# A change to a kernel

A Trainium2 kernel in Tile. Each change is traced through the code before it is run; then its result is given, and at the end why.

## The inputs

From the reference program:

~~~python
kernel_name = 'mk_flamingo_gated_d4_seqx_r8_5355d6'
~~~

The reference program's inputs, by name, type and shape:

~~~text
x: float32 [2, 256, 512]
ctx_4096: float32 [2, 512, 512]
g_xattn: float32 [4]
g_ffn: float32 [4]
L0_xattn_Wq: float32 [512, 4096]
L0_xattn_Wk: float32 [512, 512]
L0_xattn_Wv: float32 [512, 512]
L0_xattn_Wo: float32 [4096, 512]
L0_ffn_W_org: float32 [512, 512]
L0_ffn_lora_down: float32 [8, 512, 64]
L0_ffn_lora_up: float32 [8, 64, 512]
L0_ffn_lora_keys: float32 [8, 128]
L0_ffn_Wq: float32 [128, 512]
L1_xattn_Wq: float32 [1536, 512]
L1_xattn_Wk: float32 [384, 512]
L1_xattn_Wv: float32 [384, 512]
L1_xattn_Wo: float32 [512, 1536]
L1_ffn_route_w: float32 [8, 512]
L1_ffn_A: float32 [8, 16, 512]
L1_ffn_Bw: float32 [8, 512, 16]
L2_xattn_Wq: float32 [512, 512]
L2_xattn_Wk: float32 [512, 128]
L2_xattn_Wv: float32 [512, 128]
L2_xattn_Wo: float32 [512, 512]
L2_ffn_gate_w: float32 [1376, 512]
L2_ffn_up_w: float32 [1376, 512]
L2_ffn_down_w: float32 [512, 1376]
L2_ffn_gate_a: float32 [16, 512]
L2_ffn_gate_b: float32 [1376, 16]
L2_ffn_up_a: float32 [16, 512]
L2_ffn_up_b: float32 [1376, 16]
L2_ffn_down_a: float32 [16, 1376]
L2_ffn_down_b: float32 [512, 16]
L3_xattn_x1_scale: float32 [1]
L3_xattn_x1_zp: float32 [1]
L3_xattn_x2_scale: float32 [1]
L3_xattn_x2_zp: float32 [1]
L3_ffn_w_gate: float32 [1376, 512]
L3_ffn_w_up: float32 [1376, 512]
L3_ffn_w_down: float32 [512, 1376]
~~~

## The kernel

This version passes the check below. Parts that the changes do not touch are left out, as marked.

~~~python
from contextlib import ExitStack
import concourse.bass as bass
import concourse.tile as tile
from concourse import mybir
from concourse.masks import make_identity
from concourse._compat import with_exitstack
FP = mybir.dt.float32
FR = mybir.dt.float32r
BF = mybir.dt.bfloat16
F16 = mybir.dt.float16
F8 = mybir.dt.float8e4
I32 = mybir.dt.int32
AF = mybir.ActivationFunctionType
ALU = mybir.AluOpType
AX = mybir.AxisListType
PSUM = bass.MemoryType.PSUM
DRAM = bass.MemoryType.DRAM
T = 512
D = 512
KC = 4
EPS = 1e-5
MAGIC = 12582912.0
KB = 256
FRA = 100
FRB = 20
HB = 48
FPA = 28
NH = 1376
ORDER = ()
HC = [(i * 128, min(128, NH - i * 128)) for i in range(11)]
class State:
    pass
def f(ap):
    return ap.bitcast(FP) if ap.dtype == FR else ap
def shaped(ap, dims):
    if len(dims) == 1:
        return ap
    if len(dims) == 2:
        return ap.rearrange("p (a b) -> p a b", b=dims[1])
    return ap.rearrange("p (a b c) -> p a b c", b=dims[1], c=dims[2])
def prod(dims):
    n = 1
    for d in dims:
        n *= d
    return n
class Mem:
    def __init__(self, s):
        self.s = s
    def fr(self, kb, *dims, p=128):
        n, o = prod(dims), int(kb * KB)
        if kb < FRA:
            assert o + n <= FRA * KB
            t = self.s.fra
        else:
            o -= FRA * KB
            assert o + n <= FRB * KB
            t = self.s.frb
        return shaped(t[:p, o:o + n], dims)
    def fp(self, kb, *dims, p=128, dt=FP):
        n, o = prod(dims), int(kb * KB)
        if dt == BF:
            t, o = self.s.fpa.bitcast(BF), 2 * o
        else:
            t = self.s.fpa if dt == FP else self.s.fpa.bitcast(dt)
        return shaped(t[:p, o:o + n], dims)
    def h16(self, kb, *dims, p=128):
        o = int(kb * 512)
        assert o + prod(dims) <= HB * 512
        return shaped(self.s.half[:p, o:o + prod(dims)], dims)
    def hl(self, kb, *dims, p=128):
        n = prod(dims) / KB
        return [self.fr(kb, *dims, p=p), self.fr(kb + n, *dims, p=p)]
class Ring:
    def __init__(self, offs):
        self.offs, self.i = list(offs), 0
    def next(self):
        o = self.offs[self.i % len(self.offs)]
        self.i += 1
        return o
def split(nc, raw, hi, lo, hi_eng="act", lo_eng="dve"):
    if hi_eng == "act":
        ins = nc.scalar.copy(hi, raw)
    elif hi_eng == "dve":
        ins = nc.vector.tensor_copy(hi, raw)
    else:
        ins = nc.gpsimd.tensor_scalar(hi, raw, 1.0, 1.0, ALU.mult, ALU.mult)
    if lo_eng == "dve":
        nc.vector.tensor_sub(lo, raw, f(hi))
    else:
        nc.gpsimd.tensor_sub(lo, raw, f(hi))
    return ins
def evac(nc, ps, hi, lo, scale=1.0):
    nc.scalar.activation(hi, ps, AF.Copy, scale=scale)
    if isinstance(scale, float) and scale == 1.0:
        nc.vector.tensor_sub(lo, ps, f(hi))
    else:
        nc.vector.scalar_tensor_tensor(lo, ps, scale, f(hi), ALU.mult, ALU.subtract)
def mm3(nc, ps, a, b, start, stop):
    nc.tensor.matmul(ps, a[0], b[0], start=start, stop=False)
    nc.tensor.matmul(ps, a[0], b[1], start=False, stop=False)
    return nc.tensor.matmul(ps, a[1], b[0], start=False, stop=stop)
def after(s, ins, dma):
    if dma is None:
        return
    info = mybir.DependencyInfo(mybir.DependencyClass.NoSync, mybir.DependencyReason.SCHED_ONLY)
    s.tc.add_manual_dep(ins.ins, dma.ins.name, info, reason="bank held until the load lands")
class InOrder:
    def __init__(self, s, engine):
        self.s, self.engine, self.on, self.last = s, engine, False, None
    def __getattr__(self, name):
        def call(*a, **k):
            ins = getattr(self.engine, name)(*a, **k)
            if self.on:
                after(self.s, ins, self.last)
            self.last = ins
            return ins
        return call
class Core:
    def __init__(self, s, nc):
        self.nc = nc
        self.tensor, self.vector, self.scalar, self.gpsimd, self.sync = (
            InOrder(s, e) for e in (nc.tensor, nc.vector, nc.scalar, nc.gpsimd, nc.sync))
    def order(self, *names):
        for n in ("tensor", "vector", "scalar", "gpsimd", "sync"):
            e = getattr(self, n)
            e.on, e.last = n in names, None
def pm(s, name, *dims, dt=FP):
    return s.pm.tile([128] + list(dims), dt, tag="m", name=name)
def small(s, tag, n=1, group="w"):
    w = 8 if n <= 8 else 16
    bufs = {"w8": 28, "w16": 8, "q16": 6}[f"{group}{w}"]
    return s.small.tile([128, w], FP, tag=f"{group}{w}", name=tag, bufs=bufs)[:, :n]
def load_split(s, dram, hi, lo, hi_eng="act", lo_eng="dve", ring=None, behind=None):
    raw = s.m.fp((ring or s.raw).next(), *hi.shape[1:], p=hi.shape[0])
    s.nc.sync.dma_start(raw, dram)
    after(s, split(s.nc, raw, hi, lo, hi_eng, lo_eng), behind)
def ln_rs(s, tb, n=1):
# ... lines 138 to 151 left out
def layernorm(s, tb, outs):
    m, rs = ln_rs(s, tb, len(outs))
    for t, out in enumerate(outs):
        s.nc.vector.tensor_scalar(out, s.x[:, tb + t, :], m[:, t:t + 1], rs[:, t:t + 1], ALU.subtract, ALU.mult)
def ln_stats(s, b, slots=None):
    s.xns[b] = [s.m.fp(o, D) for o in slots or (s.xn.next(), s.xn.next())]
    layernorm(s, 2 * b, s.xns[b])
def ln_t(s, b, sums=None):
    nc = s.nc
    for t, xn in enumerate(s.xns.pop(b)):
        tb = 2 * b + t
        ps = pm(s, "lnT", KC, 128)
        for kc in range(KC):
            nc.tensor.transpose(ps[:, kc, :], xn[:, kc * 128:(kc + 1) * 128], s.ident)
        hi, lo = (z[:, :, tb * 128:(tb + 1) * 128] for z in s.xT)
        if sums is None:
# ... lines 168 to 172 left out
def add_x(s, tb, ps, g):
    with s.tc.high_priority(offset=200):
        s.nc.vector.scalar_tensor_tensor(s.x[:, tb, :], ps, g, s.x[:, tb, :], ALU.mult, ALU.add)
def setup(ctx, tc, x_d, gx_d, gf_d, ctxT_d, ctx_d):
# ... lines 177 to 180 left out
    const = ctx.enter_context(tc.tile_pool(name="const", bufs=1))
    s.const = const
    s.small = ctx.enter_context(tc.tile_pool(name="small", bufs=4))
    s.dram = ctx.enter_context(tc.tile_pool(name="scratch", bufs=1, space=DRAM))
    s.pm = ctx.enter_context(tc.tile_pool(name="pm", bufs=4, space=PSUM))
    s.psS = ctx.enter_context(tc.tile_pool(name="psS", bufs=2, space=PSUM))
    s.x = const.tile([128, 4, D], FP, name="x")
    s.fra = const.tile([128, FRA * KB], FR, name="fra")
    s.fpa = const.tile([128, FPA * KB], FP, name="fpa")
    s.frb_pool = tc.tile_pool(name="frb", bufs=1)
    pool = s.frb_pool.__enter__()
    s.frb = pool.tile([128, FRB * KB], FR, name="frb")
    s.half = pool.tile([128, HB * 512], F16, name="half")
# ... lines 194 to 198 left out
    s.ident = const.tile([128, 128], FP, name="ident")
    make_identity(nc, s.ident)
    nc = s.nc
    s.cmax2, s.cmax, s.hmax = (const.tile([128] + d, FP, name=f"cmax{i}") for i, d in enumerate(([2, KC], [KC], [KC])))
    s.identb = const.tile([128, 128], BF, name="identb")
    nc.vector.tensor_copy(s.identb, s.ident)
    s.nhalf = const.tile([128, 2], FP, name="nhalf")
    nc.gpsimd.memset(s.nhalf, -0.5)
    g = const.tile([128, 8], FP, name="g")
    s.g = const.tile([128, 8], FP, name="gt")
    s.gx_d, s.gf_d, s.graw = gx_d, gf_d, g
    return s
def load_gains(s):
    nc = s.nc
    nc.sync.dma_start(s.graw[:, 0:4], s.gx_d.unsqueeze(0).to_broadcast([128, 4]))
    nc.sync.dma_start(s.graw[:, 4:8], s.gf_d.unsqueeze(0).to_broadcast([128, 4]))
    nc.scalar.activation(s.g, s.graw, AF.Tanh)
def load_x(s):
    for b in range(2):
        s.nc.sync.dma_start(s.x[:, 2 * b:2 * b + 2, :], s.x_d[b].rearrange("(t p) d -> p t d", p=128))
class Half:
    def __init__(self, s):
        self.s = s
        self.sv, self.out = (s.const.tile([128, 1], FP, name=f"hs{i}") for i in range(2))
    def set(self, hmax, wmax):
# ... lines 224 to 228 left out
        ps = pm(s, "hps", 512)
        nc.tensor.matmul(ps[:, 0:1], ones, b, start=True, stop=True)
        nc.vector.tensor_scalar(b, ps[:, 0:1], 2.0 ** -90, 2.0 ** 90, ALU.max, ALU.min)
        nc.vector.tensor_scalar(b.bitcast(I32), b.bitcast(I32), 0x7F800000, None, ALU.bitwise_and)
# ... lines 233 to 235 left out
def amax(s, out, src):
    s.nc.vector.tensor_reduce(out, f(src), AX.X, ALU.max, apply_absolute_value=True)
class Attn:
    def __init__(self, s, HD, kT, v, ering, pring, eTring):
        self.s, self.HD, self.kT, self.v = s, HD, kT, v
        self.e, self.p, self.eT = ering, pring, eTring
        self.sps, self.es, self.ss, self.ps, self.eTs = {}, {}, {}, {}, {}
    def scores(self, q, g, key, b, qb):
        s, nc = self.s, self.s.nc
        sps = s.psS.tile([128, 1024], FP, tag="S", name="S")
        qs = [t[:, b * 256 + qb * 128:b * 256 + (qb + 1) * 128] for t in q]
        mm3(nc, sps[:, 0:512], qs, [self.kT(g, i)[:, b * 512:(b + 1) * 512] for i in range(2)], True, True)
        mm3(nc, sps[:, 512:768], qs,
            [self.kT(g, i)[:, 1024 + b * 256:1024 + (b + 1) * 256] for i in range(2)], True, True)
        self.sps[key, qb] = sps[:, 0:768]
    def exps(self, key, qb):
        s, nc = self.s, self.s.nc
        ps = self.sps.pop((key, qb))
        nm = small(s, "nm")
        nc.vector.tensor_reduce(nm, ps, AX.X, ALU.max, negate=True)
        e = s.m.fp(self.e.next(), 768)
        if qb == 0:
            self.ss[key] = small(s, "ss", 2)
        nc.scalar.activation(e, ps, AF.Exp, bias=nm, accum_out=self.ss[key][:, qb:qb + 1])
        self.es[key, qb] = e
    def sums(self, key):
        s, nc = self.s, self.s.nc
        rs = small(s, "rs", 2)
        nc.vector.reciprocal(rs, self.ss[key])
        nc.vector.tensor_scalar(rs, rs, 2.0 ** 14, None, ALU.mult)
        self.ss[key] = rs
    def parts(self, key):
        s, nc = self.s, self.s.nc
        rs = self.ss.pop(key)
        p = self.ps[key] = s.m.h16(self.p.next(), 4, 768)
        for qb in range(2):
            e, hi, lo = self.es.pop((key, qb)), p[:, qb, :], p[:, 2 + qb, :]
            nc.scalar.activation(hi, e, AF.Copy, scale=rs[:, qb:qb + 1])
            nc.vector.scalar_tensor_tensor(lo, e, rs[:, qb:qb + 1], hi, ALU.mult, ALU.subtract)
    def turn(self, key):
        t = self.eTs[key] = self.s.m.h16(self.eT.next(), 24, 128)
        self.s.nc.sync.dma_start_transpose(t, self.ps.pop(key).rearrange("p a k -> p (a k)"))
    def values(self, g, key, b):
        s, nc = self.s, self.s.nc
        ps = pm(s, "avp", 512)
        eT = self.eTs.pop(key).rearrange("p (i q c) k -> p i q c k", i=2, q=2)
        out = ps[:self.HD, :256].rearrange("p (q k) -> p q k", q=2)
        for c in range(6):
            tb = 4 * b + c if c < 4 else 8 + 2 * b + c - 4
            mm3(nc, out, [self.v(g, i, tb) for i in range(2)], [eT[:, i, :, c, :] for i in range(2)], c == 0, c == 5)
        return ps
def l0x(s, nxt_layer, w3, wq_d, wk_d, wv_d, wo_d):
# ... lines 288 to 296 left out
    def ks(nb, kc):
        if nb < 2:
            return [cT[nb][i][:, kc, :] for i in range(2)]
        return [s.xT[i][:, kc, :] for i in range(2)]
    def kproj(nb):
        ps = [pm(s, "kps", 512) for _ in range(4)]
        order = [(kc, g) for kc in range(KC) for g in range(4)]
        for kc, g in order if nb == 0 else sorted(order, key=lambda z: z[1]):
            mm3(nc, ps[g], [w[:, kc, g * 128:(g + 1) * 128] for w in wk], ks(nb, kc), kc == 0, kc == KC - 1)
            if kc == KC - 1:
                evac(nc, ps[g], *[kTb[g][i][:, nb * 512:(nb + 1) * 512] for i in range(2)])
# ... lines 308 to 333 left out
    def vproj(tb):
        ps = pm(s, "vps", 4, 128)
        for kc in range(KC):
            a = [t[:, (tb % 4) * 128:(tb % 4 + 1) * 128] for t in ks(tb // 4, kc)]
            mm3(nc, ps.rearrange("p a b -> p (a b)"), a, [w[:, kc % 2, :] for w in (wv01, wv23)[kc // 2]],
                kc == 0, kc == KC - 1)
        evac(nc, ps.rearrange("p a b -> p (a b)"), vb[0][:, tb, :], vb[1][:, tb, :], half.sv)
# ... lines 341 to 347 left out
    def emit_load(name, d, h):
        raws[name, h] = m.fp(rawr.next(), 512)
        nc.sync.dma_start(raws[name, h], d[h])
    def emit_split_w(name, h):
        if name == "q":
            t = wq[h] = m.hl(wqr.next(), KC, 128)
            dst = [z.rearrange("p a b -> p (a b)") for z in t]
        else:
            dst = wo[h] = m.hl(wor.next(), D)
        split(nc, raws.pop((name, h)), *dst, lo_eng="pool")
    def emit_q(h, part=None):
        if part != 1:
            qps[h] = pm(s, "qps", 512)
        for kc in range(KC) if part is None else range(2 * part, 2 * part + 2):
            mm3(nc, qps[h], [w[:, kc, :] for w in wq[h]], [t[:, kc, :] for t in s.xT], kc == 0, kc == KC - 1)
        if part == 0:
            return
        q[h] = m.hl(qr.next(), T)
        if part is None:
            evac_q(h)
    def evac_q(h):
        evac(nc, qps.pop(h), q[h][0], q[h][1], scale)
    def emit_wo(hp, b, qb):
        ps = pm(s, "wops", 512)
        for j in range(2):
            mm3(nc, ps, [o[:, qb * 128:(qb + 1) * 128] for o in oT[2 * hp + j, b]], wo[2 * hp + j], j == 0, j == 1)
        add_x(s, 2 * b + qb, ps, gain)
    units = [(2 * hp + j, b) for hp in range(16) for b in range(2) for j in range(2)]
    def emit_s(u):
        if u < len(units):
            h, b = units[u]
            for qb in range(2):
                at.scores(q[h], h // 8, (h, b), b, qb)
    def emit_e(u):
        if u < len(units):
            for qb in range(2):
                at.exps(units[u], qb)
    def emit_split_of(n):
        hp, k = n // 4, n % 4
        name, h = (("o", 2 * hp + 1), ("q", 2 * hp + 5), ("o", 2 * hp + 2), ("q", 2 * hp + 6))[k]
        return (name, h) if h < 32 else None
    emit_load("q", wq_d, 0)
    emit_load("q", wq_d, 1)
    emit_load("o", wo_d, 0)
    for tb in range(8):
        vproj(tb)
    emit_split_w("q", 0)
    emit_q(0)
    emit_load("q", wq_d, 2)
    emit_s(0)
    emit_e(0)
    emit_split_w("q", 1)
    emit_q(1)
    emit_s(1)
    at.sums(units[0])
    at.parts(units[0])
    at.turn(units[0])
    emit_e(1)
    for tb in range(8, 12):
        vproj(tb)
    emit_s(2)
    emit_split_w("o", 0)
    emit_load("q", wq_d, 3)
    at.sums(units[1])
    at.parts(units[1])
    at.turn(units[1])
    emit_e(2)
    emit_split_w("q", 2)
    emit_q(2)
    at.sums(units[2])
    at.parts(units[2])
    emit_split_w("q", 3)
    emit_load("q", wq_d, 4)
    emit_load("o", wo_d, 1)
    emit_q(3)
    emit_split_w("q", 4)
    emit_load("q", wq_d, 5)
    early = nxt_layer.load(Ring([22, 24, 26]))
    job = None
    nc.order(*ORDER)
    for u, (h, b) in enumerate(units):
        hp, k = u // 4, u % 4
        if u % 2 and u > 3:
            w3.store()
        if u % 2 and 0 < u < 52:
            w3.load(u // 2)
        w = emit_split_of(u + 2)
        if w:
            emit_load(w[0], wq_d if w[0] == "q" else wo_d, w[1])
        ps = at.values(h // 8, (h, b), b)
        if u + 2 < len(units):
            at.turn(units[u + 2])
        emit_s(u + 3)
        oT[h, b] = m.hl(orr.next(), 256)
        evac(nc, ps[:, :256], oT[h, b][0], oT[h, b][1], half.out)
        emit_e(u + 3)
        if 2 <= u < 54:
            if u % 2 == 0:
                job = w3.step(False)
                next(job)
            else:
                list(job)
        if u >= 56:
            next(early, None)
            if u >= 59:
                next(early, None)
        more = u + 3 < len(units)
        if more:
            at.sums(units[u + 3])
        if k >= 2:
            emit_wo(hp, 0, k - 2)
        elif hp > 0:
            emit_wo(hp - 1, 1, k)
        part = (1, 0, 1, 0)[k]
        h2 = 2 * hp + (3, 4, 4, 5)[k]
        if 3 < h2 < 32:
            emit_q(h2, part)
        if more:
            at.parts(units[u + 3])
        if part and 3 < h2 < 32:
            evac_q(h2)
        w = emit_split_of(u)
        if w:
            emit_split_w(*w)
    ln_stats(s, 0)
    nc.order()
    nxt_layer.load_keys()
    nxt_layer.ln(0)
    for qb in range(2):
        emit_wo(15, 1, qb)
    ln_stats(s, 1)
def selector(nc, t, width):
    n = t.shape[1]
    nc.gpsimd.memset(t, 1.0)
    nc.gpsimd.affine_select(out=t, in_=t, compare_op=ALU.is_ge, fill=0.0, base=0,
                            pattern=[[1, n]], channel_multiplier=-width)
    nc.gpsimd.affine_select(out=t, in_=t, compare_op=ALU.is_ge, fill=0.0, base=width - 1,
                            pattern=[[-1, n]], channel_multiplier=width)
class L0F:
    def __init__(self, s, worg_d, ld_d, lu_d, keys_d, wq_d):
        self.s, self.d = s, (worg_d, ld_d, lu_d, keys_d, wq_d)
        self.sums, self.ops, self.q, self.e, self.cf, self.hT = {}, {}, {}, {}, {}, {}
    def load(self, ring):
        s, nc, m = self.s, self.s.nc, self.s.m
        self.worg, self.ld = ([[t[:, kc, :] for t in m.hl(o, KC, D)] for kc in range(KC)] for o in (16, 32))
        self.lu = [[m.fr(108 + 2 * kc, D), m.fr((116, 118, 64, 66)[kc], D)] for kc in range(KC)]
        for w, d in zip((self.worg, self.ld, self.lu), self.d):
            for kc in range(KC):
                load_split(s, d[:, kc, :], w[kc][0], w[kc][1], lo_eng="dve" if kc % 2 else "pool", ring=ring)
                yield
    def load_keys(self):
        s, nc, m = self.s, self.s.nc, self.s.m
        self.wq, self.sel, self.keys = m.fp(0, KC, 128), m.fp(3, 512, p=8), m.fp(6, 8)
        nc.sync.dma_start(self.wq, self.d[4])
        nc.sync.dma_start(self.keys, self.d[3])
        selector(nc, self.sel, 64)
    def xT(self, b):
        return [t[:, :, b * 256:(b + 1) * 256] for t in self.s.xT]
    def ln(self, b):
        self.sums[b] = small(self.s, "sums", 2 * KC)
        ln_t(self.s, b, self.sums[b])
    def base(self, b, t):
        s = self.s
        if t == 0:
            self.ops[b] = s.psS.tile([128, 2, 512], FP, tag="S", name="ops0f")
        for kc in range(KC):
            mm3(s.nc, self.ops[b][:, t, :], [z[:, kc, t * 128:(t + 1) * 128] for z in self.xT(b)],
                self.worg[kc], kc == 0, False)
    def query(self, b):
        s, nc = self.s, self.s.nc
        mean = small(s, "mean", KC)
        nc.vector.tensor_add(mean, self.sums[b][:, 0:KC], self.sums[b][:, KC:2 * KC])
        ps = pm(s, "qps0f", 512)
        for kc in range(KC):
            nc.tensor.matmul(ps[:, 0:1], self.wq[:, kc, :], mean[:, kc:kc + 1], start=kc == 0, stop=kc == KC - 1)
        self.q[b] = small(s, "q0f")
        nc.vector.tensor_scalar(self.q[b], ps[:, 0:1], 1.0 / 256.0, 1.0 / 128.0 ** 0.5, ALU.mult, ALU.mult)
    def scores(self, b):
        s, nc = self.s, self.s.nc
        ps = pm(s, "sps0f", 512)
        nc.tensor.matmul(ps[0:1, 0:8], self.q[b], self.keys, start=True, stop=True)
        nm, ss, rs = (small(s, t)[:1] for t in ("nm0f", "ss0f", "rs0f"))
        e = self.e[b] = small(s, "e0f", 8)[:1]
        nc.vector.tensor_reduce(nm, ps[0:1, 0:8], AX.X, ALU.max, negate=True)
        nc.scalar.activation(e, ps[0:1, 0:8], AF.Exp, bias=nm, accum_out=ss)
        nc.vector.reciprocal(rs, ss)
        nc.vector.tensor_scalar(e, e, rs, None, ALU.mult)
    def coef(self, b):
        s, nc = self.s, self.s.nc
        tps = pm(s, "tps0f", 512)
        nc.tensor.transpose(tps[0:8, 0:1], self.e[b], s.ident[0:1, 0:1])
        eT = small(s, "eT0f")[:8]
        nc.vector.tensor_copy(eT, tps[0:8, 0:1])
        self.e[b] = eT
    def spread(self, b):
        s, nc = self.s, self.s.nc
        cps = pm(s, "cps0f", 512)
        for c in range(4):
            nc.tensor.matmul(cps[:, c:c + 1], self.sel[:, c * 128:(c + 1) * 128], self.e[b], start=c == 0, stop=c == 3,
                             skip_group_check=True)
        self.cf[b] = small(s, "coef", 4)
        nc.vector.tensor_copy(self.cf[b], cps[:, 0:4])
    def h_mm(self, b, c):
        s = self.s
        ps = pm(s, "hps0f", 512)
        for kc in range(KC):
            mm3(s.nc, ps[:, :256], [w[:, c * 128:(c + 1) * 128] for w in self.ld[kc]],
                [t[:, kc, :] for t in self.xT(b)], kc == 0, kc == KC - 1)
        return ps
    def h_evac(self, b, c, ps):
        s = self.s
        if b not in self.hT:
            self.hT[b] = [s.m.fr(o, 4, 256) for o in ((48, 52), (56, 60))[b]]
        hT = self.hT[b]
        evac(s.nc, ps[:, :256], hT[0][:, c, :], hT[1][:, c, :], self.cf[b][:, c:c + 1])
    def delta(self, b, t):
        s = self.s
        for c in range(4):
            mm3(s.nc, self.ops[b][:, t, :], [h[:, c, t * 128:(t + 1) * 128] for h in self.hT[b]],
                self.lu[c], False, c == 3)
        add_x(s, 2 * b + t, self.ops[b][:, t, :], s.g[:, 4:5])
# ... lines 569 to 583 left out
def l1x(s, l2_kv, w3, l1, wq_d, wk_d, wv_d, wo_d):
# ... lines 585 to 592 left out
    def spread(ps, i, n, dst, scale=1.0):
        evac(nc, ps[0:96, 0:n], *[dst(i, j)[0:96] for j in range(2)], scale)
        evac(nc, ps[96:128, 0:n], *[dst(3, j)[32 * i:32 * i + 32] for j in range(2)], scale)
    def kproj(src, c0, n):
        for i in range(3):
            ps = pm(s, "kps1", 512)
            for kc in range(KC):
                mm3(nc, ps[:, :n], [w[:, kc, i * 128:(i + 1) * 128] for w in wk], src(kc), kc == 0, kc == KC - 1)
            spread(ps, i, n, lambda g, j: kTb[g][j][:, c0:c0 + n])
    def vproj(src, tb):
        ps = pm(s, "vps1", 512)
        for kc in range(KC):
            mm3(nc, ps[:, :384], src(kc), [w[:, kc, :] for w in wv], kc == 0, kc == KC - 1)
        evac(nc, ps[:, :384], vb[0][:, tb, :], vb[1][:, tb, :], half.sv)
    def csrc(h, a, n):
        return lambda kc: [cT[h][i][:, kc, a:a + n] for i in range(2)]
    def xsrc(a, n):
        return lambda kc: [t[:, kc, a:a + n] for t in s.xT]
# ... lines 611 to 635 left out
    def emit_load(name, d, qd, i):
        raws[name, qd, i] = m.fp(rawr.next(), 512)
        nc.sync.dma_start(raws[name, qd, i], d[qd, i])
    def emit_split(name, qd, i, dst):
        split(nc, raws.pop((name, qd, i)), *dst, lo_eng="pool")
    def emit_q(qd, i):
        wq = m.hl(wqr.next(), 512)
        emit_split("q", qd, i, wq)
        ps = pm(s, "qps1", 512)
        for kc in range(KC):
            mm3(nc, ps, [w[:, kc * 128:(kc + 1) * 128] for w in wq], [t[:, kc, :] for t in s.xT], kc == 0, kc == KC - 1)
        for h in (4 * qd + i, 4 * qd + 3):
            if h not in q:
                q[h] = m.hl(qr.next(), T, p=96)
        spread(ps, i, 512, lambda g, j: q[4 * qd + g][j], scale)
    def emit_wo_split(qd, i):
        wo[qd, i] = m.hl(wor.next(), D)
        emit_split("o", qd, i, wo[qd, i])
    def emit_wo(qd, tb):
        ps = pm(s, "wops1", 512)
        b, qb = tb // 2, tb % 2
        for i in range(3):
            mm3(nc, ps, [o[:, qb * 128:(qb + 1) * 128] for o in oT[qd, b, i][1]], wo[qd, i], i == 0, i == 2)
            if qb == 1:
                ofree.append(oT[qd, b, i][0])
        add_x(s, tb, ps, gain)
    units = [(h, b) for h in range(12) for b in range(2)] + [(h, b) for b in range(2) for h in range(12, 16)]
    def emit_s(u):
        if u < len(units):
            h, b = units[u]
            for qb in range(2):
                at.scores(q[h], h // 4, (h, b), b, qb)
            for qb in range(2):
                at.exps((h, b), qb)
# ... lines 670 to 674 left out
    for tb in range(12):
        vproj(csrc(tb // 4, tb % 4 * 128, 128) if tb < 8 else xsrc((tb - 8) * 128, 128), tb)
        if tb == 3:
            at.sums(units[0])
            at.parts(units[0])
            at.turn(units[0])
        elif tb == 7:
            emit_q(0, 1)
            emit_s(2)
# ... lines 684 to 687 left out
    for u, (h, b) in enumerate(units):
        qd, k = u // 8, u % 8
        ps = at.values(h // 4, (h, b), b)
        if u + 2 < len(units):
            at.sums(units[u + 2])
            at.parts(units[u + 2])
            at.turn(units[u + 2])
        i = h % 4
        if i < 3:
            kb = ofree.pop(0)
            oT[qd, b, i] = (kb, m.hl(kb, 256))
            evac(nc, ps[0:96, :256], *[o[0:96] for o in oT[qd, b, i][1]], half.out[0:96])
        else:
            for i in range(3):
                evac(nc, ps[32 * i:32 * i + 32, :256], *[o[96:128] for o in oT[qd, b, i][1]],
                     half.out[32 * i:32 * i + 32])
        if qd < 3:
            if k in (1, 3, 5):
                emit_load("q", wq_d, qd + 1, k // 2)
            if k in (3, 5, 7):
                emit_q(qd + 1, k // 2 - 1)
        if k in (2, 4, 5):
            emit_load("o", wo_d, qd, k // 2 - 1 if k < 5 else 2)
        emit_s(u + 3)
        if k in (4, 6, 7):
            emit_wo_split(qd, k // 2 - 2 if k < 7 else 2)
        if k < 2 and qd > 0:
            emit_wo(qd - 1, k + 2)
        if qd < 3 and k == 7:
            emit_wo(qd, 0)
            emit_wo(qd, 1)
        if 17 <= u < 21:
            l2_kv.load_q(u - 17)
        if u == 22:
            l2_kv.load_w()
        if qd == 3:
            if k == 0:
                l1.load()
                l2_kv.load(0)
            elif k == 3:
                l2_kv.k(0)
            elif k == 4:
                l2_kv.v(0)
            elif k == 5:
                l2_kv.k(1)
            elif k == 6:
                l2_kv.v(1)
            elif k == 7:
                emit_wo(3, 0)
                emit_wo(3, 1)
                ln_stats(s, 0)
                l2_kv.k(2)
        if u % 3 == 0:
            w3.store()
            list(w3.step())
    for tb in range(2, 4):
        emit_wo(3, tb)
    ln_t(s, 0)
    l2_kv.v(2)
    ln_stats(s, 1)
    l1.logits(0)
    l1.h(0)
    l1.route(0)
    l1.weights(0)
    l1.apply(0)
def l1f_prep(s, rw_d):
    nc, c = s.nc, s.const
    s.rw = [c.tile([128, KC, 8], FR, name=f"rw{i}") for i in range(2)]
    raw = s.m.fp(27.5, KC, 8)
    nc.sync.dma_start(raw, rw_d)
    split(nc, raw, s.rw[0], s.rw[1])
    s.rev = c.tile([128, 2, 8], FP, name="rev")
    nc.gpsimd.iota(s.rev, pattern=[[0, 2], [-1, 8]], base=8, channel_multiplier=0,
                   allow_small_or_imprecise_dtypes=True)
    t = s.m.fp(27, 128, p=8)
    selector(nc, t, 16)
    s.sel1 = c.tile([8, 128], FR, name="sel1r")
    nc.vector.tensor_copy(s.sel1, t)
class L1F:
    def __init__(self, s, a_d, bw_d):
        self.s, m = s, s.m
        self.a, self.bw, self.d = m.hl(40, KC, 128), m.hl(44, D), (a_d, bw_d)
        self.lT, self.hps, self.lg, self.rT, self.whs = {}, {}, {}, {}, {}
    def load(self):
        for w, d in zip((self.a, self.bw), self.d):
            load_split(self.s, d, w[0], w[1], "pool", "pool")
    def xT(self, b):
        return [t[:, :, b * 256:(b + 1) * 256] for t in self.s.xT]
    def logits(self, b):
        s, nc = self.s, self.s.nc
        ps = pm(s, "lps", 512)
        for kc in range(KC):
            mm3(nc, ps[0:8, :256], [w[:, kc, :] for w in s.rw], [t[:, kc, :] for t in self.xT(b)],
                kc == 0, kc == KC - 1)
        self.lT[b] = s.m.fp(22, 256, p=8)
        nc.scalar.copy(self.lT[b], ps[0:8, :256])
    def h(self, b):
        s = self.s
        self.hps[b] = pm(s, "hps1f", 512)
        for kc in range(KC):
            mm3(s.nc, self.hps[b][:, :256], [w[:, kc, :] for w in self.a], [t[:, kc, :] for t in self.xT(b)],
                kc == 0, kc == KC - 1)
    def route(self, b):
        s, nc = self.s, self.s.nc
        tps = pm(s, "tps1f", 2, 8)
        for t in range(2):
            nc.tensor.transpose(tps[:, t, :], self.lT[b][:, t * 128:(t + 1) * 128], s.ident[0:8, 0:8])
        lg, eq = (small(s, t, 16).rearrange("p (t e) -> p t e", e=8) for t in ("lg", "eq"))
        mx, m2 = small(s, "mx", 2), small(s, "m2", 2)
# ... lines 797 to 804 left out
    def weights(self, b):
        s, nc = self.s, self.s.nc
        ps = pm(s, "rps1f", 512)
        for t in range(2):
            nc.tensor.transpose(ps[0:8, t * 128:(t + 1) * 128], self.lg[b][:, t, :], s.ident)
        rT = self.rT[b] = s.m.hl(64, 256, p=8)
        evac(nc, ps[0:8, :256], rT[0], rT[1])
    def apply(self, b):
        s, nc = self.s, self.s.nc
        ps = pm(s, "bps1f", 512)
        for i in range(2):
            nc.tensor.matmul(ps[:, :256], s.sel1, self.rT[b][i], start=i == 0, stop=i == 1)
        rB, wh = s.m.fp(23, 256), s.m.fp(24, 256)
        nc.scalar.copy(rB, ps[:, :256])
        nc.vector.tensor_tensor(wh, self.hps.pop(b)[:, :256], rB, ALU.mult)
        self.whs[b] = s.m.hl(66, 256)
        split(nc, wh, self.whs[b][0], self.whs[b][1])
    def out(self, b):
        s = self.s
        for t in range(2):
            ps = pm(s, "ops1f", 512)
            mm3(s.nc, ps, [w[:, t * 128:(t + 1) * 128] for w in self.whs[b]], self.bw, True, True)
            add_x(s, 2 * b + t, ps, s.g[:, 5:6])
class L2KV:
    def __init__(self, s, wq_d, wk_d, wv_d):
        self.s, self.wq_d, self.wd, self.c = s, wq_d, (wk_d, wv_d), {}
        s.kst = s.dram.tile([3, 16, 8, 1024], FP, name="kst")
        s.v2st = s.dram.tile([128, 8, 8, 32], F16, name="v2st")
        self.half = s.half2 = Half(s)
    def load_w(self):
        self.w = [self.s.m.hl(o, KC, 128) for o in (32, 36)]
        for w, d in zip(self.w, self.wd):
            load_split(self.s, d, w[0], w[1], "pool", "pool")
        wmax = small(self.s, "wmax2", KC)
        amax(self.s, wmax, self.w[1][0])
        self.half.set(self.s.cmax, wmax)
    def load_q(self, kc):
        s = self.s
        if kc == 0:
            self.wq = s.m.hl(16, KC, D)
        load_split(s, self.wq_d[:, kc, :], self.wq[0][:, kc, :], self.wq[1][:, kc, :], "pool", "pool")
    def load(self, quarter):
        s, m = self.s, self.s.m
        c = self.c[quarter] = [m.fr(o, KC, 256) for o in (48, 104)]
        sl = slice(quarter * 256, (quarter + 1) * 256)
        for k2 in range(2):
            ks = slice(2 * k2, 2 * k2 + 2)
            load_split(s, s.ctxT[:, ks, sl], c[0][:, ks, :], c[1][:, ks, :], "pool", "pool")
    def proj(self, quarter, i):
        s = self.s
        ps = pm(s, "kv2ps", 512)
        for kc in range(KC):
            mm3(s.nc, ps[:, :256], [w[:, kc, :] for w in self.w[i]], [t[:, kc, :] for t in self.c[quarter]],
                kc == 0, kc == KC - 1)
        return ps
    def k(self, quarter):
        s, nc = self.s, self.s.nc
        ps = self.proj(quarter, 0)
        kk = s.m.fr(60, 2, 256)
        evac(nc, ps[:, :256], kk[:, 0, :], kk[:, 1, :])
        dst = s.kst[:, :, :, quarter * 256:(quarter + 1) * 256].rearrange("p r g t -> (r g) p t")
        nc.sync.dma_start(dst[:, 0:2, :], f(kk))
        nc.sync.dma_start(dst[:, 2, :], f(kk[:, 0, :]))
        ps = self.proj(quarter, 1)
        if quarter < 3:
            self.load(quarter + 1)
        self.vT = s.m.fp(26, 256)
        nc.scalar.copy(self.vT, ps[:, :256])
    def v(self, quarter):
        s, nc = self.s, self.s.nc
        vT = self.vT
        ps = pm(s, "v2tp", 2, 128)
        for c in range(2):
            nc.tensor.transpose(ps[:, c, :], vT[:, c * 128:(c + 1) * 128], s.ident)
        vv = s.m.h16(42, 2, 8, 32)
        for c in range(2):
            evac(nc, ps[:, c, :].rearrange("p (g d) -> p g d", d=16), vv[:, c, :, 0:16], vv[:, c, :, 16:32],
                 self.half.sv)
        nc.sync.dma_start(s.v2st[:, 2 * quarter:2 * quarter + 2], vv)
def l2x(s, l1, kv, nxt_layer, wo_d):
# ... lines 885 to 900 left out
    qst = [[s.dram.tile([3, 16, 2, 4, 256], FP, name=f"qst{c}{b}") for b in range(2)] for c in range(4)]
    def emit_q(c, b):
        ps = pm(s, "q2ps", 512)
        sl = slice(b * 256, (b + 1) * 256)
        for kc in range(KC):
            mm3(nc, ps[:, :256], [w[:, kc, c * 128:(c + 1) * 128] for w in wq], [t[:, kc, sl] for t in s.xT],
                kc == 0, kc == KC - 1)
        qq = m.hl(qqr.next(), 256)
        evac(nc, ps[:, :256], qq[0], qq[1], 0.25)
        st = qst[c][b].rearrange("p r w j t -> (r w j) p t")
        nc.sync.dma_start(st[:, 0:2, :], f(qq[0]).unsqueeze(1).to_broadcast([128, 2, 256]))
        nc.sync.dma_start(st[:, 2, :], f(qq[1]))
        for base in (0, 1):
            nc.sync.dma_start(f(qs[c][64 * base:64 * base + 48, b]),
                              qst[c][b][:, :, base].rearrange("p r j t -> (p r) j t"))
    def emit_kload(g, half=None):
        if half != 1:
            kss[g] = m.fr(ksr.next(), 1024)
        sl = slice(0, 1024) if half is None else slice(half * 512, (half + 1) * 512)
        for base in (0, 64):
            nc.sync.dma_start(f(kss[g][base:base + 48, sl]), s.kst[:, :, g, sl].rearrange("p r t -> (p r) t"))
    def emit_wload(g):
        wos[g] = m.hl(wor.next(), D)
        load_split(s, wo_d[g], wos[g][0], wos[g][1], lo_eng="pool", ring=wraw, behind=nxt_layer.behind)
    def emit_s(g, b, j):
        hh = 4 * (g % 2) + j
        base = 64 * (hh % 2)
        sps = s.psS.tile([128, 2, 512], FP, tag="S", name="S2")
# ... lines 929 to 939 left out
    def emit_n(g, b, j):
        ee, ss, rs = es.pop((g, b, j))
        nc.vector.reciprocal(rs, ss)
        nc.vector.tensor_scalar(rs, rs, 2.0 ** 14, None, ALU.mult)
        p = m.h16(prr.next(), 4, 512)
        for qb in range(2):
            e, hi, lo, r = ee[qb], p[:, qb, :], p[:, 2 + qb, :], rs[:, qb:qb + 1]
            nc.gpsimd.tensor_scalar(hi, e, r, 1.0, ALU.mult, ALU.mult)
            nc.vector.scalar_tensor_tensor(lo, e, r, hi, ALU.mult, ALU.subtract)
        eTs[g, b, j] = t = m.h16(eTr.next(), 16, 128)
        nc.sync.dma_start_transpose(t, p.rearrange("p a k -> p (a k)"))
# ... lines 951 to 967 left out
    def emit_wo(c, tb):
        sl = slice(tb * 128, (tb + 1) * 128)
        ps = pm(s, "wo2ps", 512)
        for gi in range(2):
            mm3(nc, ps, [t[:, sl] for t in oTs[2 * c + gi]], wos[2 * c + gi], gi == 0, gi == 1)
        add_x(s, tb, ps, gain)
# ... lines 974 to 1004 left out
    for u in range(n + 2):
        if u % 16 == 6 and u // 16 < 4:
            if u // 16 < 3:
                emit_kload(2 * (u // 16) + 2)
            emit_wload(2 * (u // 16))
            emit_wload(2 * (u // 16) + 1)
        if u % 16 == 1 and 0 < u // 16 < 4:
            emit_kload(2 * (u // 16) + 1)
        if u + 3 < n:
# ... lines 1014 to 1022 left out
        if u >= 2:
            emit_av(*units[u - 2])
            if u % 8 == 1:
                c, b = (u - 2) // 16, (u - 2) // 8 % 2
                pend += [(c, 2 * b), (c, 2 * b + 1)]
            elif u % 8 in (2, 3) and pend:
                emit_wo(*pend.pop(0))
        if u == 62:
# ... lines 1031 to 1038 left out
class L2F:
    def __init__(self, s, gw_d, uw_d, dw_d, ga_d, gb_d, ua_d, ub_d, da_d, db_d):
        self.s = s
        self.d = dict(gw=gw_d, uw=uw_d, dw=dw_d, ga=ga_d, gb=gb_d, ua=ua_d, ub=ub_d, da=da_d, db=db_d)
        self.st, self.w, self.dw, self.hT, self.acc, self.behind = {}, {}, {}, {}, {}, None
        self.hr, self.dr = Ring([32, 34, 36]), Ring([38, 42, 60] * 3 + [66, 70])
        self.rawr, self.dwr, self.sr = Ring([0, 4, 8, FPA]), Ring([22, 16] + [24, 22] * 6), Ring([18, 20])
        self.sgr, self.hdr = Ring([12, 13]), Ring([14, 15])
        self.blocks = [(i * 256, min(256, NH - i * 256)) for i in range(6)]
    def stack(self, name, kb, a=0, n=None, ring=None):
        s, nc, m = self.s, self.s.nc, self.s.m
        d = self.d[name]
        n = n or d.shape[1] - a
        p0 = 32 if name in ("ga", "ua", "db") else 64
        t = self.st[name, a] = m.fr(kb, n, p=96)
        for c0 in range(0, n, 512):
# ... lines 1055 to 1062 left out
    def fold_w(self, bi, k):
        s, nc, m = self.s, self.s.nc, self.s.m
        h0, hn = self.blocks[bi]
        wd, a, bb = ((self.d["gw"], self.st["ga", 0], self.st["gb", 0]),
                     (self.d["uw"], self.st["ua", 0], self.st["ub", 0]))[k]
        o = 18 if bi == 0 else self.rawr.next()
        raw = m.fp(o, KC, hn) if o < FPA else s.l2raw[:, :, :hn]
        ld = nc.sync.dma_start(raw, wd[:, :, h0:h0 + hn])
        ps = s.psS.tile([128, 4, 256], FP, tag="S", name="wfold")
        for kc in range(KC):
            after(s, nc.tensor.matmul(ps[:, kc, :hn], a[:, kc * 128:(kc + 1) * 128], bb[:, h0:h0 + hn],
                                      start=kc % 2 == 0, stop=kc % 2 == 1, skip_group_check=True), ld)
        nc.vector.tensor_tensor(raw, ps[:, :, :hn], raw, ALU.add)
        w = self.w[bi, k] = m.hl((46 + 3 * k) if bi == 5 else (80, 16)[bi % 2] + 8 * k, KC, hn)
        split(nc, raw, w[0], w[1], lo_eng="pool")
    def fold_dw(self, c):
        s, nc, m = self.s, self.s.nc, self.s.m
        h0, hn = HC[c]
        raw = m.fp(self.dwr.next(), D, p=hn)
        ld = nc.sync.dma_start(raw, self.d["dw"][h0:h0 + hn, :])
        da = self.st["da", 0][:, h0:h0 + hn] if c < 2 else self.st["da", 256][:, h0 - 256:h0 - 256 + hn]
        ps = s.psS.tile([128, 2, 512], FP, tag="S", name="dfold")[:, 0, :]
        after(s, nc.tensor.matmul(ps[:hn, :], da, self.st["db", 0], start=True, stop=True), ld)
        nc.vector.tensor_tensor(raw, ps[:hn, :], raw, ALU.add)
        w = self.dw[c] = m.hl(self.dr.next(), D, p=hn)
        split(nc, raw, w[0], w[1], lo_eng="pool")
    def hidden(self, c, b):
# ... lines 1090 to 1093 left out
        ps = s.psS.tile([128, 2, 512], FP, tag="S", name="gu2")
# ... lines 1095 to 1104 left out
    def down(self, c, b):
        s, nc = self.s, self.s.nc
        for t in range(2):
            tb = 2 * b + t
            if tb not in self.acc:
                self.acc[tb] = pm(s, "acc2", 512)
            self.last = mm3(nc, self.acc[tb], [h[:, t * 128:(t + 1) * 128] for h in self.hT[c, b]], self.dw[c], c == 0, c == 10)
            if c == 10:
                add_x(s, tb, self.acc[tb], s.g[:, 6:7])
    def early(self):
        for args in (("gb", 66), ("ga", 77), ("ub", 71.5), ("ua", 96), ("db", 98), ("da", 79, 0, 256)):
            yield from self.stack(*args)
        for k in range(2):
            self.fold_w(0, k)
            for _ in range(4):
                yield
    def run(self, beside):
# ... lines 1122 to 1127 left out
        for c, b in order:
            if (c, b) not in self.hT:
                self.hidden(c, b)
            for bk in folds.get((c, b), ()):
                self.fold_w(*bk)
            if (c, b) == (1, 0):
# ... lines 1134 to 1136 left out
                self.behind = None
                list(self.stack("da", 54, 256, ring=self.dwr))
            if prev:
                self.down(*prev)
# ... lines 1141 to 1144 left out
        self.down(*prev)
def bc(ap, n=32):
    return ap.unsqueeze(2).to_broadcast([ap.shape[0], ap.shape[1], n])
def blk(ap):
    return ap.rearrange("p (b k) -> p b k", k=32)
def mx_scale(s, src, k, group="w", behind=None):
    nc = s.nc
    p, nb = src.shape[0], src.shape[1]
    am, sc, inv = (small(s, t, 16, group)[:p, :nb] for t in ("am", "sc", "inv"))
    ins = nc.vector.tensor_reduce(am, src, AX.X, ALU.max, apply_absolute_value=True)
    if behind is not None:
        after(s, ins, behind)
    ai = am.bitcast(I32)
    nc.vector.tensor_scalar(ai, ai, 0x7F800000, None, ALU.bitwise_and)
    nc.vector.tensor_scalar(sc, am, k, 2.0 ** -96, ALU.mult, ALU.max)
    nc.vector.reciprocal(inv, sc)
    return sc, inv
class L3W:
    def __init__(self, s, wg_d, wu_d, wd_d):
        nc = s.nc
        self.s, self.done, self.v, self.out = s, 0, {}, None
        s.w3 = [s.dram.tile([NH, D], BF, name=f"w3q{i}") for i in range(2)]
        s.d3 = s.dram.tile([D, 1408], BF, name="d3q")
        zero = s.const.tile([128, 32], BF, name="zero32")
        nc.gpsimd.memset(zero, 0.0)
        self.vr, self.cr, self.qr = Ring([18, 22]), Ring([24]), Ring([26, 27])
        self.jobs = []
        for i, wd in enumerate((wg_d, wu_d)):
            for h0, hn in HC:
                self.jobs.append((wd[h0:h0 + hn, :], s.w3[i][h0:h0 + hn, :]))
        for c in range(4):
            rows = slice(c * 128, (c + 1) * 128)
            for a, n in ((0, 512), (512, 512), (1024, 352)):
                self.jobs.append((wd_d[rows, a:a + n], s.d3[rows, a:a + n]))
            nc.sync.dma_start(s.d3[rows, NH:], zero)
    def load(self, j):
        if j < len(self.jobs):
            p, n = self.jobs[j][0].shape
            self.v[j] = self.s.m.fp(self.vr.next(), n, p=p)
            self.s.nc.sync.dma_start(self.v[j], self.jobs[j][0])
    def step(self, ahead=True):
        j = self.done
        if j >= len(self.jobs):
            return
        nc, m = self.s.nc, self.s.m
        if j not in self.v:
            self.load(j)
        self.done += 1
        p, n = self.jobs[j][0].shape
        v, c, out = self.v.pop(j), m.fp(self.cr.next(), n, p=p), m.fp(self.qr.next(), n, p=p, dt=BF)
        if ahead:
            self.load(j + 1)
        sc, inv = mx_scale(self.s, blk(v), 0.25, "q")
        nc.gpsimd.tensor_tensor(blk(v), blk(v), bc(inv), ALU.mult)
        yield
        nc.vector.tensor_scalar(v, v, 6.0, -6.0, ALU.min, ALU.max)
        nc.vector.tensor_scalar(c.bitcast(I32), v.bitcast(I32), 0x7F800000, None, ALU.bitwise_and)
        nc.vector.tensor_scalar(c, c, 1.0, 1.5 * 2.0 ** 22, ALU.max, ALU.mult)
        nc.gpsimd.tensor_tensor(v, v, c, ALU.add)
        nc.gpsimd.tensor_tensor(v, v, c, ALU.subtract)
        nc.gpsimd.tensor_tensor(blk(out), blk(v), bc(sc), ALU.mult)
        self.out = self.jobs[j][1], out
    def store(self):
        if self.out:
            self.s.nc.sync.dma_start(*self.out)
        self.out = None
def l3_load(s, i, behind):
    if i == 0:
        s.wT3 = [s.l3p.tile([128, KC, NH], BF, name=f"wT3{i}") for i in range(2)]
        s.dT3 = s.l3p.tile([128, 11, D], BF, name="dT3")
    t, d = ((s.wT3[0], s.w3[0]), (s.wT3[1], s.w3[1]), (s.dT3, s.d3))[i]
    after(s, s.nc.sync.dma_start_transpose(t, d), behind)
class L3:
    def __init__(self, s, s1_d, z1_d, s2_d, z2_d):
        nc, wp = s.nc, s.l3p
        self.s = s
        sz = wp.tile([128, 4], FP, name="sz")
# ... lines 1222 to 1224 left out
        k = wp.tile([128, 10], FP, name="kq")
# ... lines 1226 to 1235 left out
        self.ones = wp.tile([128, 128], BF, name="ones_bf")
        nc.gpsimd.memset(self.ones, 1.0)
        self.B = wp.tile([128, 2, 4, D], BF, name="Bq")
# ... lines 1239 to 1244 left out
        self.raw, self.A, self.sA, self.xq, self.xqT, self.iq, self.iT = {}, {}, {}, {}, {}, {}, {}
    def load(self, i):
        s = self.s
        self.raw[i] = s.m.fp(self.tr.next(), D)
        s.nc.sync.dma_start(self.raw[i], s.ctx[i // 4, (i % 4) * 128:(i % 4 + 1) * 128, :])
    def prep(self, i, behind):
        s, nc = self.s, self.s.nc
        i2, z2, c1, kc = self.kb
        b, c = i // 4, i % 4
        t = self.raw.pop(i)
        after(s, nc.vector.tensor_scalar(t, t, i2, z2, ALU.mult, ALU.add), behind)
        nc.vector.tensor_scalar(t, t, 0.0, 255.0, ALU.max, ALU.min)
        nc.vector.tensor_scalar(self.B[:, b, c, :], t, MAGIC, MAGIC + 128.0, ALU.add, ALU.subtract)
    def colsum(self, b):
        s, nc = self.s, self.s.nc
        i2, z2, c1, kc = self.kb
        ps = s.psS.tile([128, 2, 512], FP, tag="S", name="sbps")[:, 0, :]
        for c in range(4):
            nc.tensor.matmul(ps, self.ones, self.B[:, b, c, :], start=c == 0, stop=c == 3)
        t = s.m.fp(self.tr.next(), D)[0:33]
        nc.vector.tensor_scalar(t, ps[0:33], c1[0:33], kc[0:33], ALU.mult, ALU.add)
        nc.vector.tensor_copy(self.SB[b], t)
        nc.vector.tensor_sub(self.SB[b][32:33], t[32:33], f(self.SB[b][32:33]))
    def quant(self, t0, n=1):
# ... lines 1269 to 1275 left out
        for k in range(n):
# ... lines 1277 to 1280 left out
            self.A[tb] = s.l3t.tile([128, D], BF, tag="Aq", name="Aq")
# ... lines 1282 to 1285 left out
    def turn(self, src, tag, behind=None):
        s, nc = self.s, self.s.nc
        ps = pm(s, tag + "p", 4, 128, dt=BF)
        for c in range(4):
            ins = nc.tensor.transpose(ps[:, c, :], src[:, c * 128:(c + 1) * 128], s.identb)
            if behind is not None:
                after(s, ins, behind)
        out = s.l3t.tile([128, 4, 128], BF, tag=tag, name=tag)
        nc.scalar.copy(out, ps)
        return out
    def attend(self, tb):
        s, nc = self.s, self.s.nc
        AT = self.turn(self.A.pop(tb), "AT")
        ps = pm(s, "o3ps", 512)
        for c in range(4):
            nc.tensor.matmul(ps, AT[:, c, :], self.B[:, tb // 2, c, :], start=c == 0, stop=False)
        nc.tensor.matmul(ps, self.pick, self.SB[tb // 2], start=False, stop=True)
        add_x(s, tb, ps, self.k[3])
    def norm(self, t0, n=1):
        s, nc = self.s, self.s.nc
        m, rs = ln_rs(s, t0, n)
        bias = small(s, "bias", n)
        nc.vector.scalar_tensor_tensor(bias, m, -1.0, rs, ALU.mult, ALU.mult)
        for k in range(n):
            tb = t0 + k
            xn = s.m.fp(s.xn.next(), D)
            nc.scalar.activation(xn, s.x[:, tb, :], AF.Identity, scale=rs[:, k:k + 1], bias=bias[:, k:k + 1])
            self.xq[tb] = s.l3t.tile([128, D], BF, tag="xq", name="xq")
            self.fp6(self.xq[tb], xn)
    def fp6(self, out, src):
        s, nc = self.s, self.s.nc
        n = src.shape[1]
        s3 = blk(src)
        sc, inv = mx_scale(s, s3, 16.0)
        y = s.l3t.tile([128, D], F8, tag="y8", name="y8")[:, :n]
        z = s.l3t.tile([128, D], BF, tag="z", name="z")[:, :n]
        nc.gpsimd.tensor_tensor(blk(y), s3, bc(inv), ALU.mult, saturate=False)
        nc.vector.tensor_scalar(z, y, 7.5 / 64.0, -7.5 / 64.0, ALU.min, ALU.max)
        nc.gpsimd.tensor_tensor(blk(out), blk(z), bc(sc), ALU.mult)
    def turn_x(self, tb, behind=None):
        self.xqT[tb] = self.turn(self.xq.pop(tb), "xqT", behind)
    def hidden(self, tb, i):
# ... lines 1328 to 1330 left out
        gu = s.psS.tile([128, 2, 512], FP, tag="S", name="gu3")
        for k in range(2):
            for kc in range(KC):
                self.mark = nc.tensor.matmul(gu[:, k, :n], xqT[:, kc, :], s.wT3[k][:, kc, a:a + n],
                                             start=kc == 0, stop=kc == KC - 1)
        sg, it = s.m.fp(self.sgr.next(), n), s.m.fp(self.itr.next(), n)
        nc.scalar.activation(sg, gu[:, 0, :n], AF.Silu)
        nc.vector.tensor_tensor(it, sg, gu[:, 1, :n], ALU.mult)
        self.iq[tb, i] = s.l3t.tile([128, D], BF, tag="iq", name="iq", bufs=4)
        self.fp6(self.iq[tb, i][:, :n], it)
    def turn_h(self, tb, i):
# ... lines 1342 to 1348 left out
        for k in range(kn):
            h0, hn = HC[k0 + k]
            nc.tensor.transpose(ps[:hn, k, :], iq[:, k * 128:k * 128 + hn], s.identb)
        full = kn if k0 + kn < 11 else kn - 1
        nc.scalar.copy(iT[:, k0:k0 + full, :], ps[:, :full, :])
        if full < kn:
            nc.scalar.copy(iT[:96, 10, :], ps[:96, full, :])
    def down(self, tb):
        s, nc = self.s, self.s.nc
        iT = self.iT.pop(tb)
        after(s, nc.scalar.activation(s.x[:, tb, :], s.x[:, tb, :], AF.Identity, bias=self.sA[tb]), self.mark)
        ps = pm(s, "o4ps", 512)
        for c, (h0, hn) in enumerate(HC):
            nc.tensor.matmul(ps, iT[:hn, c, :], s.dT3[:hn, c, :], start=c == 0, stop=c == 10)
        add_x(s, tb, ps, s.g[:, 7:8])
        nc.sync.dma_start(s.out_d[tb // 2, (tb % 2) * 128:(tb % 2 + 1) * 128, :], s.x[:, tb, :])
# ... lines 1365 to 1402 left out
        for tb in range(4):
# ... lines 1404 to 1414 left out
def close_frb(s):
    s.frb_pool.__exit__(None, None, None)
    s.frb = None
    s.l3p = s.ctx_stack.enter_context(s.tc.tile_pool(name="l3p", bufs=1))
    s.l2raw = s.l3p.tile([128, KC, 256], FP, name="l2raw")
    s.l3t = s.ctx_stack.enter_context(s.tc.tile_pool(name="l3t", bufs=2))
# ... lines 1421 to 1423 left out
    def at(names):
        return [a[n] for n in names.split()]
# ... lines 1426 to 1429 left out
    w3 = L3W(s, *at("w_gate w_up w_down"))
# ... lines 1431 to 1444 left out
_NAMES = ("x gx gf ctxT ctx l0wq l0wk l0wv l0wo worg ld lu keys wq0f l1wq l1wk l1wv l1wo rw a1f bw "
# ... lines 1446 to 1449 left out
    def pk(w):
        return c(w.reshape(4, 128, -1).transpose(1, 0, 2))
    def interleave(w):
        n = w.shape[-1] // 384
        h = w.reshape(w.shape[:-1] + (n, 4, 96))
        last = h[..., 3, :].reshape(w.shape[:-1] + (n, 3, 32))
        return np.concatenate([h[..., :3, :], last], axis=-1)
    def rows3(w):
        o = np.zeros((3, 2, 16, w.shape[1]), w.dtype)
        o[:, 0] = w
        return o.reshape(96, -1)
# ... lines 1461 to 1495 left out
def kernel(**inputs):
# ... lines 1497 to 1502 left out
    for name in _NAMES:
        arr = lay[name]
        arrays["in_" + name] = arr
        args.append(nc.dram_tensor("in_" + name, arr.shape, mybir.dt.from_np(arr.dtype), kind="ExternalInput").ap())
    args.append(nc.dram_tensor("out_0", (2, 256, 512), FP, kind="ExternalOutput").ap())
# ... lines 1508 to 1512 left out
~~~

## The check

Each version is built for the chip and then run in the instruction-level simulator with its race detector on. The run must end, and the outputs must be finite and agree with the reference within bounds. A version can fail by a data race, a semaphore race, a deadlock, NaN or inf, wrong values, a read of memory that it has not written, or a refusal by the build. The simulator fills memory that was never written with NaN and refuses most reads of bytes that still belong to an earlier tile. Tile gives a tile its slot at its first write; tiles of one tag take their slots in the order in which the code first writes them, while other ready work may be reordered; a deadlock over slots is found when the kernel is built. The race detector takes semaphore waits and drains, with what follows from them, as order. Queue order serves between TensorE's matmuls and transposes, except in the row-tile case below; on another engine it does not order a compute instruction's write after an earlier compute instruction's read, whatever the distance. It also counts as data races, when nothing orders them, two engines on one PSUM bank and 32-partition quadrant, reads included; two matmuls from different row tiles of one tiling mode into one bank and quadrant; and two Pool instructions in which different Q7 cores both read or both write the same 16 partitions, the cores being counted from each operand's start partition. A wait on an engine's compute instruction covers its earlier compute instructions. Most reads of SBUF or PSUM bytes last written under another tensor's name are refused, padding included.

## Change 1, to the kernel above

~~~diff
--- before.py
+++ after.py
@@ -26,7 +26,8 @@
 HB = 48
 FPA = 28
 NH = 1376
-ORDER = ()
+ORDER = ("tensor", "vector", "scalar")
+W0 = 2
 HC = [(i * 128, min(128, NH - i * 128)) for i in range(11)]
 class State:
     pass
@@ -391,6 +392,9 @@
     emit_load("o", wo_d, 0)
     for tb in range(8):
         vproj(tb)
+        if tb >= W0:
+            list(w3.step())
+            w3.store()
     emit_split_w("q", 0)
     emit_q(0)
     emit_load("q", wq_d, 2)
@@ -427,10 +431,10 @@
     nc.order(*ORDER)
     for u, (h, b) in enumerate(units):
         hp, k = u // 4, u % 4
-        if u % 2 and u > 3:
+        if u % 4 == 1:
             w3.store()
-        if u % 2 and 0 < u < 52:
-            w3.load(u // 2)
+            if u < 52:
+                w3.load(w3.done)
         w = emit_split_of(u + 2)
         if w:
             emit_load(w[0], wq_d if w[0] == "q" else wo_d, w[1])
@@ -442,10 +446,10 @@
         evac(nc, ps[:, :256], oT[h, b][0], oT[h, b][1], half.out)
         emit_e(u + 3)
         if 2 <= u < 54:
-            if u % 2 == 0:
+            if u % 4 == 2:
                 job = w3.step(False)
                 next(job)
-            else:
+            elif u % 4 == 3:
                 list(job)
         if u >= 56:
             next(early, None)
@@ -737,7 +741,7 @@
                 emit_wo(3, 1)
                 ln_stats(s, 0)
                 l2_kv.k(2)
-        if u % 3 == 0:
+        if u % 2 == 0:
             w3.store()
             list(w3.step())
     for tb in range(2, 4):
@@ -1178,7 +1182,7 @@
                 self.jobs.append((wd_d[rows, a:a + n], s.d3[rows, a:a + n]))
             nc.sync.dma_start(s.d3[rows, NH:], zero)
     def load(self, j):
-        if j < len(self.jobs):
+        if j < len(self.jobs) and j not in self.v:
             p, n = self.jobs[j][0].shape
             self.v[j] = self.s.m.fp(self.vr.next(), n, p=p)
             self.s.nc.sync.dma_start(self.v[j], self.jobs[j][0])
~~~

### Trace

1. The diff, in order.
 - `ORDER` becomes three engine names, so `nc.order(*ORDER)` chains tensor, vector and scalar instructions in the `l0x` loop. `W0 = 2` is new.
 - The `vproj` loop over 8 blocks adds `list(w3.step())` and `w3.store()` for tb >= 2. This touches `fpa` at 18, 22, 24, 26, 27 KiB, tag `q16`, and DRAM `w3q`.
 - The `l0x` loop stores and loads at `u % 4 == 1` only, with `w3.load(w3.done)`.
 - The `l0x` jobs start at `u % 4 == 2` and end at `u % 4 == 3`.
 - The `l1x` loop runs a step every second unit instead of every third.
 - `L3W.load` skips a job already in `self.v`.

2. Does the new order chain close a cycle over slots? `InOrder` adds a NoSync edge from each instruction to the previous one on the same engine, in code order. Code order must then fit the slots.
 - `psS` has 2 slots. `emit_s(u + 3)` takes both, and its `exps` come later in the same unit, before the next `emit_s`.
 - `pm` has 4. `emit_q` with part 0 holds one bank into the next unit, where `values` and `emit_wo` take one each: three live at most.
 - `q16` has 6, and a step takes `am`, `sc`, `inv`. One job spans u%4 = 2 and 3, so the next job's three fit.
 Every edge points from earlier code to later code, so the program order itself is a legal schedule. No cycle is found.

3. Do the early steps have their data and space? At tb = 2, `self.v` is empty, so `load(0)` takes `vr` slot 18 and `load(1)` takes 22. tb = 3 runs job 1 at 22 and loads job 2 at 18. At tb = 7, job 5 runs and job 6 is loaded at 18, leaving `done` = 6. Each job is stored at once. Input bytes come from the DRAM weights by DMA before the first read. The live raws from `emit_load` sit in `rawr`, whose offsets are left out. In the unit loop those raws are live beside `w3` jobs too, so this adds no new pairing for that ring. `vproj` itself uses only `pm`, the operands from `ks`, `half.sv` and the named weight and value buffers. Nothing printed is overwritten here.

4. Are the job indices in the `l0x` loop sound? u = 1: `out` is None, and `load(6)` is skipped because 6 is in `v`, which is what the guard is for. u = 2: `step(False)` pops job 6; u = 3 finishes it. u = 5 stores job 6 and loads job 7 at slot 22. Middle: u = 26 starts job 12. Last: u = 49 loads job 18, u = 50 starts it, u = 51 ends it, u = 53 stores it. Steps at 2, 6, ..., 50 are 13, so `done` = 6 + 13 = 19. `early` uses 22, 24, 26 from u = 56, after that store. This part closes.

5. Are all jobs done by the end of `l1x`? There are 22 + 12 = 34 jobs. `units` has 24 + 8 = 32 entries, and steps occur at u = 0, 2, ..., 30. The step at u = 2m handles job 19 + m, so job 33 falls at u = 28, and u = 30 stores it. The count closes: nothing is missed.

6. Who else uses the `w3` bytes late in `l1x`? Previously 26 jobs were done on entry, one more each at u = 0, 3, ..., 21 (job 33), with the last store at u = 24. Now jobs 31, 32, 33 run at u = 24, 26, 28. The `qd == 3` section begins at u = 24:
 - k = 3, u = 27: `l2_kv.k(0)`.
 - k = 4, u = 28: `l2_kv.v(0)`.
 - k = 5, u = 29: `l2_kv.k(1)`.
 - k = 6, u = 30: `l2_kv.v(1)`.
 - k = 7, u = 31: `l2_kv.k(2)`.
 `k` contains `self.vT = s.m.fp(26, 256)` and `nc.scalar.copy(self.vT, ps[:, :256])`: fp32, 256 elements, bytes 26624 to 27648 of each partition of `fpa`.

7. Does a `w3` output live there at that time? `qr = Ring([26, 27])` advances once per job, so an even job uses 26. `fp` with BF takes element 2 * 6656 = 13312, byte 26624, and 512 bf16 make 1024 bytes: the same range as `vT`. Job 32 is even. By index, 22 + 3 * 3 = 31 is the first of chunk c = 3, so job 32 is `wd_d[384:512, 512:1024]`, p = 128, n = 512. It fills all 1024 bytes on all partitions.

8. Order of these accesses. u = 26: `list(w3.step())` writes job 32's `out` at 26 and sets `self.out`, with no store yet. u = 27: `l2_kv.k(0)` writes `vT` over it; 27 is odd, so no `w3` call runs. u = 28: `l2_kv.v(0)` reads `vT`, and at the end `w3.store()` issues `dma_start(*self.out)`, reading bytes 26624 to 27648. The last writer in code order is the `vT` copy. Tile's access history on `fpa` makes the copy wait for the Pool write and the DMA wait for the copy, so there is no data race, and on every schedule the DMA carries `vT`. Both views are of the one tensor `fpa`, so the refusal for another tensor's bytes does not apply.

9. Other meetings. Job 33 uses 27 at u = 28 and is stored at u = 30; `vT` ends at byte 27648, where 27 begins, so it survives. Job 31 uses 27 and is stored at u = 26. `l1.logits` and `apply` use 22, 23, 24 only after the loop. The `s.raw` and score rings in `l1x` are left out; nothing is claimed of them.

10. What does the DMA put in `s.d3[384:512, 512:1024]`? Raw fp32 halves read as bf16. Half of the values are the low 16 bits of an fp32 result copied from PSUM, whose mantissa is dense: the projection sums products of split operands over four `kc`. A low half has all eight exponent bits set in about 1 of 256 cases. With 128 x 256 = 32768 low halves, about 128 values are NaN or inf; even those that are finite range over huge exponents.

11. Where does this go? `l3_load` transposes `s.d3` into `dT3`, and `L3.down` multiplies chunks c = 4 to 7 of it into `ps`, then `add_x` adds `ps` to `s.x`, which is sent to `out_d`. A NaN in `dT3` reaches its output column for every token; columns 384 to 511 are affected.

12. Weighing. The order chain, early jobs, guard and job count all close. The certain fault is job 32's stored quantised block, replaced at u = 27 by `vT` before its store at u = 28. No access there is unordered, uninitialised or refused. The forecast is NaN or inf in layer 3's down projection and the output; merely wrong finite values would be the outcome only if no low half had a full exponent, which is very unlikely.

Verdict before the run: it produces NaN or inf (chance of passing: 4 in 100).

### Result

The version produced NaN or inf.

~~~text
NonfiniteError: fpa_71 has 115 nan elements, 0.17547607421875%
~~~

## Trying a fix

Step 8 found it. In the message, `fpa_71` is `s.fpa`, and 115 NaN at 0.17547607421875% means 65536 elements: job 32's 128 by 512 bf16 block, read as `vT` bits. Its DMA must precede `l2_kv.k(0)` in code, so each step is now followed by its store.

~~~diff
--- before.py
+++ after.py
@@ -743,6 +743,6 @@
                 l2_kv.k(2)
         if u % 2 == 0:
+            list(w3.step())
             w3.store()
-            list(w3.step())
     for tb in range(2, 4):
         emit_wo(3, tb)
~~~

Job 32 is now stored at u = 26, so the `vT` copy of u = 27 waits for that DMA's read. Job 33 is stored at u = 28, and nothing is pending on entry, since u = 53 stored job 18. No space or slot is added. The remaining risk lies in the left-out rings `s.raw` and `rawr`, which now meet jobs up to u = 28; an overlap hidden by the first stop is possible but not likely. Chance of passing: 84 in 100.

The patched version passed the check.

The pass bears out the overwrite and cures it: job 32's DMA now stands before the `vT` copy in code (not run on a chip). "must precede `l2_kv.k(0)`" is too strong: another offset for `vT` would also part them. A `w3.store()` before `l2_kv.k(0)` is another place. Given up is the gap between each step and its store. The forecast on `s.raw` and `rawr` was a guess at left-out lines.

## Why change 1 failed

By the kernel's code, a block at a hand-placed offset has to be drained before code reuses its bytes. Tile orders the accesses as written and does not know which value the store was meant to carry. Before the change, job 32 ran at u = 18 and was stored at u = 21, six units ahead of `l2_kv.k(0)`; nothing but that distance protected it. A chip would be harmed: the ordered sequence itself stores the wrong bytes (not run).

The trace in hindsight. Steps 5 to 8 decided it. Their recount agrees: 6 + 13 = 19 jobs on entry, 34 in all, and 19 + 13 = 32 at u = 26.

Step 12 places the first sign of the fault too late: "NaN or inf in layer 3's down projection and the output". The message names `fpa_71`, with an element count that fits the store's bf16 view, so the first report comes before layer 3; the consequence in step 11 was not run.

The NaN count bears out step 10's estimate. Step 3 rested in part on left-out ring offsets; step 9 named such rings and claimed nothing of them. The patched version keeps the order chain, the early steps and the job counts, so its pass agrees with steps 2 to 5: no deadlock was found, and the outputs stayed within bounds.

To carry over. When a change moves background jobs that write hand-placed scratch offsets, recompute the unit at which the last jobs are stored and compare it with the first reuse of the same bytes by the next stage. A framework that orders the accesses will still store the overwritten data.
